# A change to a kernel

A Trainium2 kernel in Tile. Each change is traced through the code before it is run; then its result is given, and at the end why.

## The inputs

The reference program's inputs, by name, type and shape:

~~~text
x: float32 [2, 1024, 256]
cond_2048: float32 [2, 512]
itok_S_0_1023: int32 [1024]
cond_1024: float32 [2, 256]
mask_BxSx1_fk1: float32 [2, 1024, 1]
mask_BxS_ff1: float32 [2, 1024]
L0_cond_ln_w: float32 [256]
L0_cond_ln_b: float32 [256]
L0_cond_Wq: float32 [256, 256]
L0_cond_bq: float32 [256]
L0_cond_Wk: float32 [256, 256]
L0_cond_bk: float32 [256]
L0_cond_Wv: float32 [256, 256]
L0_cond_bv: float32 [256]
L0_cond_W_emb: float32 [512, 512]
L0_cond_b_emb: float32 [512]
L0_cond_ln2_w: float32 [256]
L0_cond_ln2_b: float32 [256]
L0_cond_W_out: float32 [256, 256]
L0_cond_b_out: float32 [256]
L1_cond_W_ada: float32 [512, 768]
L1_cond_b_ada: float32 [768]
L1_cond_gamma: float32 [256]
L1_cond_beta: float32 [256]
L1_cond_W_in: float32 [256, 1024]
L1_cond_conv_w: float32 [512, 1, 4]
L1_cond_conv_b: float32 [512]
L1_cond_W_xp: float32 [512, 96]
L1_cond_W_dt: float32 [64, 512]
L1_cond_b_dt: float32 [512]
L1_cond_A_log: float32 [512, 16]
L1_cond_D_param: float32 [512]
L1_cond_W_out: float32 [512, 256]
L2_cond_norm1_g: float32 [256]
L2_cond_norm1_b: float32 [256]
L2_cond_norm2_g: float32 [256]
L2_cond_norm2_b: float32 [256]
L2_cond_Wx: float32 [512, 256]
L2_cond_bx: float32 [512]
L2_cond_Wz: float32 [512, 256]
L2_cond_bz: float32 [512]
L2_cond_Wf: float32 [256, 512]
L2_cond_bf: float32 [256]
L2_cond_Wada: float32 [768, 512]
L2_cond_bada: float32 [768]
L2_cond_Wc1: float32 [512, 512]
L2_cond_bc1: float32 [512]
L2_cond_Wc2: float32 [512, 512]
L2_cond_bc2: float32 [512]
L2_cond_Wdbc1: float32 [96, 512]
L2_cond_Wdt1: float32 [512, 64]
L2_cond_bdt1: float32 [512]
L2_cond_Alog1: float32 [512, 16]
L2_cond_Dp1: float32 [512]
L2_cond_Wdbc2: float32 [96, 512]
L2_cond_Wdt2: float32 [512, 64]
L2_cond_bdt2: float32 [512]
L2_cond_Alog2: float32 [512, 16]
L2_cond_Dp2: float32 [512]
L3_cond_norm_w: float32 [256]
L3_cond_norm_b: float32 [256]
L3_cond_q_w: float32 [256, 256]
L3_cond_q_b: float32 [256]
L3_cond_k_w: float32 [256, 256]
L3_cond_k_b: float32 [256]
L3_cond_v_w: float32 [256, 256]
L3_cond_v_b: float32 [256]
L3_cond_emb_w: float32 [512, 512]
L3_cond_emb_b: float32 [512]
L3_cond_sb_norm_w: float32 [256]
L3_cond_sb_norm_b: float32 [256]
L3_cond_out_w: float32 [256, 256]
L3_cond_out_b: float32 [256]
~~~

## The kernel

This version passes the check below.

~~~python
from contextlib import ExitStack
import numpy as np
import concourse.bass as bass
import concourse.tile as tile
from concourse import mybir
from concourse._compat import with_exitstack
from concourse.masks import make_identity
F32 = mybir.dt.float32
I32 = mybir.dt.int32
AF = mybir.ActivationFunctionType
ALU = mybir.AluOpType
AX = mybir.AxisListType
PSUM = bass.MemoryType.PSUM
DRAM = bass.MemoryType.DRAM
P = 128
B, T, D = 2, 1024, 256
NB = T // P
E = 512
NM = E // P
NS = 16
R = 64
TH = 512
HD0 = 32
NG = 4
HD3 = 16
EPS = 1e-5
def _vec(v):
    return np.asarray(v).reshape(-1, P).T
def _mat(w):
    w = np.asarray(w)
    return w.reshape(-1, P, w.shape[1]).transpose(1, 0, 2)
def _per_channel(w):
    w = np.asarray(w).reshape(E, -1)
    return w.reshape(NM, P, -1).transpose(1, 0, 2).reshape(P, -1)
def _flat(*parts):
    return np.concatenate([np.asarray(p).reshape(P, -1) for p in parts], axis=1)
def _tall(w):
    w = np.asarray(w)
    return np.concatenate([w, np.zeros((P - w.shape[0], w.shape[1]), w.dtype)], axis=0)
def _interleave_bc(w):
    w = np.asarray(w)
    bc = w[:, R:].reshape(w.shape[0], 2, NS).transpose(0, 2, 1).reshape(w.shape[0], 2 * NS)
    return np.concatenate([w[:, :R], bc], axis=1)
def _pad_heads(w, at=None):
    w = np.asarray(w)
    w = w.reshape(-1, D // HD3, HD3)
    out = np.zeros((w.shape[0], D // HD3, 32), w.dtype)
    out[:, :, :HD3] = w
    if at is not None:
        out[:, :, HD3 + at] = 1.0
    return out.reshape(w.shape[0], -1)
def _columns(a):
    parts = {
        "ln_w": _vec(a["L0_cond_ln_w"]),
        "ln_b": _vec(a["L0_cond_ln_b"]),
        "bk": _vec(a["L0_cond_bk"]),
        "b_emb": _vec(a["L0_cond_b_emb"]),
        "ln2_w": _vec(a["L0_cond_ln2_w"]),
        "ln2_b": _vec(a["L0_cond_ln2_b"]),
        "b_ada1": _vec(a["L1_cond_b_ada"]),
        "gamma": _vec(a["L1_cond_gamma"]),
        "beta": _vec(a["L1_cond_beta"]),
        "conv_w": _per_channel(a["L1_cond_conv_w"]),
        "conv_b": _vec(a["L1_cond_conv_b"]),
        "bdt_0": _vec(a["L1_cond_b_dt"]),
        "D_0": _vec(a["L1_cond_D_param"]),
        "bz": _vec(a["L2_cond_bz"]),
        "bx": _vec(a["L2_cond_bx"]),
        "norm2_g": _vec(a["L2_cond_norm2_g"]),
        "norm2_b": _vec(a["L2_cond_norm2_b"]),
        "bc1": _vec(a["L2_cond_bc1"]),
        "bc2": _vec(a["L2_cond_bc2"]),
        "bdt_1": _vec(a["L2_cond_bdt1"]),
        "bdt_2": _vec(a["L2_cond_bdt2"]),
        "D_1": _vec(a["L2_cond_Dp1"]),
        "D_2": _vec(a["L2_cond_Dp2"]),
        "norm_w": _vec(a["L3_cond_norm_w"]),
        "norm_b": _vec(a["L3_cond_norm_b"]),
        "q_b": _vec(_pad_heads(np.asarray(a["L3_cond_q_b"])[None], 1)),
        "k_b": _vec(_pad_heads(np.asarray(a["L3_cond_k_b"])[None], 0)),
        "emb_b": _vec(a["L3_cond_emb_b"]),
        "sb_w": _vec(a["L3_cond_sb_norm_w"]),
        "sb_b": _vec(a["L3_cond_sb_norm_b"]),
        "A_0": _per_channel(a["L1_cond_A_log"]),
        "A_1": _per_channel(a["L2_cond_Alog1"]),
        "A_2": _per_channel(a["L2_cond_Alog2"]),
    }
    offs, n = {}, 0
    for k, v in parts.items():
        offs[k] = n
        n += v.shape[1]
    return offs, np.concatenate(list(parts.values()), axis=1)
def _layout(a):
    offs, cols = _columns(a)
    cond = np.asarray(a["cond_2048"])
    masks = [
        np.asarray(a["mask_BxSx1_fk1"]).reshape(B, T),
        np.asarray(a["mask_BxS_ff1"]).reshape(B, T),
    ]
    g = lambda name: np.asarray(a[name])
    arrays = {
        "x": g("x"),
        "idx": g("itok_S_0_1023").reshape(NB, P).T,
        "cond": cond.reshape(B, E // P, P).transpose(2, 1, 0),
        "cols": cols,
        "mask_rows": np.stack(masks),
        "mask_cols": np.concatenate([m.reshape(B * NB, P).T for m in masks], axis=1),
        "rows": np.concatenate(
            [
                g("L0_cond_bq"), g("L0_cond_bv"), g("L0_cond_b_out"),
                g("L1_cond_b_ada")[2 * D :],
                g("L2_cond_norm1_g"), g("L2_cond_norm1_b"), g("L2_cond_bada"), g("L2_cond_bf"),
                g("L3_cond_v_b"), g("L3_cond_out_b"),
            ]
        ),
        "w0": _flat(*(_mat(a[f"L0_cond_{n}"]) for n in ("Wq", "Wk", "Wv", "W_out"))),
        "w1a": _flat(_mat(a["L1_cond_W_in"])),
        "w1b": _flat(
            _mat(_interleave_bc(a["L1_cond_W_xp"])), _tall(a["L1_cond_W_dt"]), _mat(a["L1_cond_W_out"])
        ),
        "w2a": _flat(_mat(g("L2_cond_Wz").T), _mat(g("L2_cond_Wx").T)),
        "w2b": _flat(_mat(g("L2_cond_Wc1").T)),
        "w2c": _flat(_mat(g("L2_cond_Wc2").T)),
        "w2d": _flat(
            _mat(_interleave_bc(g("L2_cond_Wdbc1").T)), _mat(_interleave_bc(g("L2_cond_Wdbc2").T)),
            _tall(g("L2_cond_Wdt1").T), _tall(g("L2_cond_Wdt2").T), _mat(g("L2_cond_Wf").T),
        ),
        "w3a": _flat(_mat(_pad_heads(a["L3_cond_q_w"])), _mat(_pad_heads(a["L3_cond_k_w"]))),
        "w3b": _flat(_mat(a["L3_cond_v_w"]), _mat(a["L3_cond_out_w"])),
        "we0": _flat(_mat(a["L0_cond_W_emb"])),
        "we1": _flat(_mat(a["L1_cond_W_ada"])),
        "we2": _flat(_mat(g("L2_cond_Wada").T)),
        "we3": _flat(_mat(a["L3_cond_emb_w"])),
    }
    return offs, {k: np.ascontiguousarray(v) for k, v in arrays.items()}
@with_exitstack
def blocks_kernel(ctx: ExitStack, tc: tile.TileContext, d: dict, out: bass.AP, offs: dict):
    nc = tc.nc
    keep = ctx.enter_context(tc.tile_pool(name="keep", bufs=1))
    small = ctx.enter_context(tc.tile_pool(name="small", bufs=2))
    dram = ctx.enter_context(tc.tile_pool(name="scratch", bufs=2, space=DRAM))
    x_sb = keep.tile([P, B * NB, D], F32, name="x_sb")
    for b in range(B):
        for h in range(2):
            k0 = b * NB + h * (NB // 2)
            nc.sync.dma_start(
                x_sb[:, k0 : k0 + NB // 2, :],
                d["x"][b, h * TH : (h + 1) * TH, :].rearrange("(k p) d -> p k d", p=P),
            )
    cols = keep.tile([P, d["cols"].shape[1]], F32, name="cols")
    nc.scalar.dma_start(cols, d["cols"])
    cond = keep.tile([P, E // P, B], F32, name="cond")
    nc.scalar.dma_start(cond, d["cond"])
    mcols = keep.tile([P, 2 * B * NB], F32, name="mcols")
    nc.scalar.dma_start(mcols, d["mask_cols"])
    idx = keep.tile([P, NB], I32, name="idx")
    nc.scalar.dma_start(idx, d["idx"])
    ident = keep.tile([P, P], F32, name="ident")
    make_identity(nc, ident)
    def col(name, i=0, n=1):
        return cols[:, offs[name] + i : offs[name] + i + n]
    def load(name, tag, queue=None):
        t = wpool.tile([P, d[name].shape[1]], F32, name=name, tag=tag, bufs=4 if tag == "w8" else 1)
        (queue or nc.sync).dma_start(t, d[name])
        return t
    def bias_rows(pool, at, n, name):
        t = pool.tile([P, n * D], F32, name=name, bufs=1)
        nc.scalar.dma_start(t, d["rows"][at * D : (at + n) * D].partition_broadcast(P))
        return t
    def view(t, at, kb, n):
        return t[:, at : at + kb * n].rearrange("p (k n) -> p k n", n=n)
    a_neg = keep.tile([P, 3, NM, NS], F32, name="a_neg")
    a_flat = a_neg.rearrange("p a m n -> p (a m n)")
    nc.scalar.activation(a_flat, col("A_0", 0, 3 * NM * NS), AF.Exp)
    nc.vector.tensor_scalar(a_flat, a_flat, -1.0, None, ALU.mult)
    def layernorm(dst, src, nb):
        mv = small.tile([P, nb, 2], F32, name="mv")
        for k in range(nb):
            st = small.tile([P, 6], F32, name="st", bufs=4)
            nc.vector.bn_stats(st, src[:, k, :])
            nc.vector.bn_aggr(mv[:, k, :], st)
        rstd = small.tile([P, nb], F32, name="rstd")
        nc.vector.tensor_scalar(rstd, mv[:, :, 1], EPS, None, ALU.add)
        nc.scalar.activation(rstd, rstd, AF.Sqrt)
        nc.vector.reciprocal(rstd, rstd)
        for k in range(nb):
            nc.vector.tensor_scalar(
                dst[:, k, :], src[:, k, :], mv[:, k, 0:1], rstd[:, k : k + 1], ALU.subtract, ALU.mult
            )
    def to_features(src, evac):
        for kb in range(2):
            for h in range(2):
                ps = mm.tile([P, TH], F32, name="ps")
                for i in range(4):
                    nc.tensor.transpose(
                        ps[:, i * P : (i + 1) * P], src[:, h * 4 + i, kb * P : (kb + 1) * P], ident
                    )
                evac(kb, h, ps)
    def half(h):
        return slice(h * TH, (h + 1) * TH)
    def affine(dst, w, b):
        def evac(kb, h, ps):
            nc.scalar.activation(dst[:, kb, half(h)], ps, AF.Identity, bias=b(kb), scale=w(kb))
        return evac
    def linear_f(w, m0, nm, src, kbs, evac, rows=P):
        for m in range(nm):
            for h in range(2):
                ps = mm.tile([P, TH], F32, name="ps")
                for kb in range(kbs):
                    nc.tensor.matmul(
                        ps[:rows, :],
                        lhsT=w[:, kb, m0 + m * rows : m0 + (m + 1) * rows],
                        rhs=src[:, kb, half(h)],
                        start=kb == 0,
                        stop=kb == kbs - 1,
                    )
                evac(m, h, ps[:rows, :])
    def linear_t(w, src, kbs, evac):
        for k in range(0, NB, 2):
            ps = mm.tile([P, TH], F32, name="ps")
            for j in range(2):
                for kb in range(kbs):
                    nc.tensor.matmul(
                        ps[:, j * D : (j + 1) * D],
                        lhsT=src[:, kb, (k + j) * P : (k + j + 1) * P],
                        rhs=w[:, kb, :],
                        start=kb == 0,
                        stop=kb == kbs - 1,
                    )
            evac(k, ps.rearrange("p (j n) -> p j n", j=2))
    def over(row, n):
        return row.unsqueeze(1).to_broadcast([P, n, D])
    def add_residual(b, bias):
        def evac(k, ps):
            t = work.tile([P, 2, D], F32, name="res", bufs=3)
            nc.vector.tensor_tensor(t, ps, over(bias, 2), ALU.add)
            xs = x_sb[:, b * NB + k : b * NB + k + 2, :]
            nc.gpsimd.tensor_tensor(xs, xs, t, ALU.add)
        return evac
    def add_gated(b, gate, src_of):
        def evac(k, ps):
            t = work.tile([P, 2, D], F32, name="res", bufs=3)
            nc.vector.tensor_tensor(t, src_of(k, ps), over(gate, 2), ALU.mult)
            xs = x_sb[:, b * NB + k : b * NB + k + 2, :]
            nc.gpsimd.tensor_tensor(xs, xs, t, ALU.add)
        return evac
    sc = keep.tile([P, E // P, B], F32, name="sc")
    nc.scalar.activation(sc, cond, AF.Silu)
    mods = {
        n: (keep.tile([P, 2, B], F32, name=f"mod_w{n}"), keep.tile([P, 2, B], F32, name=f"mod_b{n}"))
        for n in (0, 1, 3)
    }
    gate1 = keep.tile([P, B, D], F32, name="gate1")
    gate2 = keep.tile([P, B, D], F32, name="gate2")
    w1m = keep.tile([P, B, D], F32, name="w1m")
    b1m = keep.tile([P, B, D], F32, name="b1m")
    def conditioning(pool):
        scb = pool.tile([P, E // P, B, P], F32, name="scb")
        nc.vector.tensor_copy(scb, sc.unsqueeze(3).to_broadcast([P, E // P, B, P]))
        we = {}
        for n in (0, 1, 2, 3):
            t = pool.tile([P, d[f"we{n}"].shape[1]], F32, name=f"we{n}")
            nc.sync.dma_start(t, d[f"we{n}"])
            we[n] = t.rearrange("p (k n) -> p k n", k=E // P)
        r1 = bias_rows(pool, 3, 1, "r1")
        r2 = bias_rows(pool, 4, 5, "r2")
        def as_columns(n, bias, scale_at, shift_at, w, b):
            ps = mm.tile([P, TH], F32, name="ps")
            for m in range(4):
                for kb in range(E // P):
                    nc.tensor.matmul(
                        ps[:, m * B : (m + 1) * B],
                        lhsT=we[n][:, kb, m * P : (m + 1) * P],
                        rhs=sc[:, kb, :],
                        start=kb == 0,
                        stop=kb == E // P - 1,
                    )
            e = small.tile([P, 4, B], F32, name="e")
            nc.vector.tensor_tensor(
                e,
                ps[:, : 4 * B].rearrange("p (m b) -> p m b", b=B),
                col(bias, 0, 4).unsqueeze(2).to_broadcast([P, 4, B]),
                ALU.add,
            )
            scale, shift = e[:, scale_at : scale_at + 2, :], e[:, shift_at : shift_at + 2, :]
            wm, bm = mods[n]
            cb = lambda name: col(name, 0, 2).unsqueeze(2).to_broadcast([P, 2, B])
            nc.vector.scalar_tensor_tensor(wm, scale, 1.0, cb(w), ALU.add, ALU.mult)
            nc.vector.scalar_tensor_tensor(bm, scale, 1.0, cb(b), ALU.add, ALU.mult)
            nc.vector.tensor_tensor(bm, bm, shift, ALU.add)
        def as_rows(n, b, at, width):
            ps = mm.tile([P, TH], F32, name="ps")
            for kb in range(E // P):
                nc.tensor.matmul(
                    ps[:, :width],
                    lhsT=scb[:, kb, b, :],
                    rhs=we[n][:, kb, at : at + width],
                    start=kb == 0,
                    stop=kb == E // P - 1,
                )
            return ps[:, :width]
        as_columns(0, "b_emb", 0, 2, "ln2_w", "ln2_b")
        as_columns(1, "b_ada1", 2, 0, "gamma", "beta")
        as_columns(3, "emb_b", 0, 2, "sb_w", "sb_b")
        for b in range(B):
            nc.vector.tensor_tensor(gate1[:, b, :], as_rows(1, b, 2 * D, D), r1, ALU.add)
            nc.vector.tensor_tensor(gate2[:, b, :], as_rows(2, b, 2 * D, D), r2[:, 4 * D :], ALU.add)
            ss = pool.tile([P, 2, D], F32, name="ss")
            nc.vector.tensor_tensor(
                ss.rearrange("p a d -> p (a d)"), as_rows(2, b, 0, 2 * D), r2[:, 2 * D : 4 * D], ALU.add
            )
            nc.vector.scalar_tensor_tensor(
                w1m[:, b, :], ss[:, 1, :], 1.0, r2[:, 0:D], ALU.add, ALU.mult
            )
            nc.vector.scalar_tensor_tensor(
                b1m[:, b, :], ss[:, 1, :], 1.0, r2[:, D : 2 * D], ALU.add, ALU.mult
            )
            nc.vector.tensor_tensor(b1m[:, b, :], b1m[:, b, :], ss[:, 0, :], ALU.add)
    def modulated_out(b, y, n, w, bias):
        layernorm(y, y, NB)
        wm, bm = mods[n]
        hT = work.tile([P, 2, T], F32, name="hT", tag="t8")
        def evac(kb, h, ps):
            nc.scalar.activation(
                hT[:, kb, half(h)], ps, AF.Silu, bias=bm[:, kb, b : b + 1], scale=wm[:, kb, b : b + 1]
            )
        to_features(y, evac)
        linear_t(w, hT, 2, add_residual(b, bias))
    def layer0(b):
        xb = x_sb[:, b * NB : (b + 1) * NB, :]
        t8 = lambda name, shape: work.tile(shape, F32, name=name, tag="t8")
        xn = t8("xn", [P, NB, D])
        layernorm(xn, xb, NB)
        xT = t8("xT", [P, 2, T])
        to_features(xn, affine(xT, lambda kb: col("ln_w", kb), lambda kb: col("ln_b", kb)))
        mrow = work.tile([P, T], F32, name="mrow", bufs=2)
        nc.scalar.dma_start(mrow, d["mask_rows"][0, b, :].partition_broadcast(P))
        nc.gpsimd.tensor_scalar(mrow, mrow, -1.0, 1.0, ALU.mult, ALU.add)
        nc.gpsimd.tensor_scalar(mrow, mrow, -1e6, None, ALU.mult)
        kT = t8("kT", [P, 2, T])
        def evac_k(m, h, ps):
            nc.vector.scalar_tensor_tensor(
                kT[:, m, half(h)], ps, col("bk", m), mrow[:, half(h)], ALU.add, ALU.add
            )
        linear_f(wk, 0, 2, xT, 2, evac_k)
        ksum = small.tile([P, 2], F32, name="ksum")
        for m in range(2):
            kmax = small.tile([P, 1], F32, name="kmax")
            nc.vector.tensor_reduce(kmax, kT[:, m, :], AX.X, ALU.max, negate=True)
            nc.scalar.activation(
                kT[:, m, :], kT[:, m, :], AF.Exp, bias=kmax, accum_out=ksum[:, m : m + 1]
            )
        nc.vector.reciprocal(ksum, ksum)
        k = t8("k", [P, NB, D])
        for t in range(0, NB, 2):
            ps = mm.tile([P, TH], F32, name="ps")
            for j in range(2):
                for m in range(2):
                    at = j * D + m * P
                    nc.tensor.transpose(
                        ps[:, at : at + P], kT[:, m, (t + j) * P : (t + j + 1) * P], ident
                    )
            nc.scalar.copy(k[:, t : t + 2, :], ps.rearrange("p (j n) -> p j n", j=2))
        v = t8("v", [P, NB, D])
        def evac_v(t, ps):
            nc.vector.tensor_tensor(v[:, t : t + 2, :], ps, over(bv, 2), ALU.add)
            for j in range(2):
                c = b * NB + t + j
                nc.vector.tensor_scalar(
                    v[:, t + j, :], v[:, t + j, :], mcols[:, c : c + 1], None, ALU.mult
                )
        linear_t(wv, xT, 2, evac_v)
        q = t8("q", [P, NB, D])
        linear_t(
            wq, xT, 2,
            lambda t, ps: nc.vector.tensor_tensor(q[:, t : t + 2, :], ps, over(bq, 2), ALU.add),
        )
        nh = NB * D // HD0
        qh = q.rearrange("p k (h e) -> p (k h) e", e=HD0)
        qmax = small.tile([P, nh], F32, name="qmax")
        nc.vector.tensor_reduce(qmax, qh, AX.X, ALU.max)
        nc.vector.tensor_tensor(qh, qh, qmax.unsqueeze(2).to_broadcast([P, nh, HD0]), ALU.subtract)
        nc.scalar.activation(q, q, AF.Exp)
        qsum = small.tile([P, nh], F32, name="qsum")
        nc.vector.tensor_reduce(qsum, qh, AX.X, ALU.add)
        nc.vector.reciprocal(qsum, qsum)
        nc.gpsimd.tensor_tensor(qh, qh, qsum.unsqueeze(2).to_broadcast([P, nh, HD0]), ALU.mult)
        qT = t8("qT", [P, 2, T])
        to_features(q, lambda kb, h, ps: nc.scalar.copy(qT[:, kb, half(h)], ps))
        att = work.tile([P, 2, P], F32, name="att", bufs=2)
        nc.vector.memset(att, 0.0)
        for m in range(2):
            ps = mm.tile([P, TH], F32, name="ps")
            for t in range(NB):
                nc.tensor.matmul(
                    ps[:, :P],
                    lhsT=k[:, t, m * P : (m + 1) * P],
                    rhs=v[:, t, m * P : (m + 1) * P],
                    start=t == 0,
                    stop=t == NB - 1,
                )
            for j in range(P // HD0):
                s = slice(j * HD0, (j + 1) * HD0)
                nc.vector.tensor_scalar(att[s, m, s], ps[s, s], ksum[s, m : m + 1], None, ALU.mult)
        y = t8("y", [P, NB, D])
        for t in range(0, NB, 2):
            ps = mm.tile([P, TH], F32, name="ps")
            for j in range(2):
                for m in range(2):
                    at = j * D + m * P
                    nc.tensor.matmul(
                        ps[:, at : at + P],
                        lhsT=qT[:, m, (t + j) * P : (t + j + 1) * P],
                        rhs=att[:, m, :],
                        start=True,
                        stop=True,
                    )
            nc.scalar.copy(y[:, t : t + 2, :], ps.rearrange("p (j n) -> p j n", j=2))
        modulated_out(b, y, 0, wo, bo)
    def ssm(n, u, w_dbc, w_dt, finish):
        dbc = work.tile([R + 2 * NS, T], F32, name="dbc", bufs=1)
        linear_f(
            w_dbc, 0, 1, u, NM,
            lambda m, h, ps: nc.scalar.copy(dbc[:, half(h)], ps),
            rows=R + 2 * NS,
        )
        bc_d = dram.tile([2 * NS, T], F32, name="bc_d")
        nc.sync.dma_start(bc_d, dbc[R:, :])
        dt = work.tile([P, NM, T], F32, name="dt", tag="big")
        dtu = work.tile([P, NM, T], F32, name="dtu", tag="big")
        for pair in range(0, NM, 2):
            ex = work.tile([P, 2, T], F32, name="ex", tag="t8")
            for i in range(2):
                m = pair + i
                for h in range(2):
                    ps = mm.tile([P, TH], F32, name="ps")
                    nc.tensor.matmul(
                        ps, lhsT=w_dt[:R, m * P : (m + 1) * P], rhs=dbc[:R, half(h)], start=True, stop=True
                    )
                    nc.scalar.activation(ex[:, i, half(h)], ps, AF.Abs, bias=col(f"bdt_{n}", m))
                    nc.vector.tensor_scalar(
                        dt[:, m, half(h)], ps, col(f"bdt_{n}", m), 0.0, ALU.add, ALU.max
                    )
            lg = dtu[:, pair : pair + 2, :]
            nc.scalar.activation(ex, ex, AF.Exp, scale=-1.0)
            nc.scalar.activation(lg, ex, AF.Ln, bias=1.0)
            for i in range(2):
                m = pair + i
                lost = work.tile([P, T], F32, name="lost", tag="t4")
                nc.vector.tensor_scalar(lost, ex[:, i, :], 1.0, 1.0, ALU.add, ALU.subtract)
                nc.gpsimd.tensor_tensor(lost, ex[:, i, :], lost, ALU.subtract)
                nc.gpsimd.tensor_tensor(lost, lg[:, i, :], lost, ALU.add)
                nc.vector.tensor_tensor(dt[:, m, :], dt[:, m, :], lost, ALU.add)
                nc.gpsimd.tensor_tensor(dtu[:, m, :], dt[:, m, :], u[:, m, :], ALU.mult)
        last = small.tile([P, NS, NM], F32, name="last")
        for h in range(2):
            ys = [accp.tile([P, TH], F32, name="acc") for _ in range(NM)]
            for s in range(NS):
                if s % 2 == 0:
                    bc = work.tile([P, 4, TH], F32, name="bc", bufs=2)
                    nc.sync.dma_start(bc, bc_d[2 * s : 2 * s + 4, half(h)].partition_broadcast(P))
                for m in range(NM):
                    da = work.tile([P, TH], F32, name="da", bufs=3)
                    nc.scalar.activation(
                        da, dt[:, m, half(h)], AF.Exp, scale=a_neg[:, n, m, s : s + 1]
                    )
                    st = work.tile([P, TH], F32, name="state", bufs=4)
                    nc.gpsimd.tensor_tensor(st, dtu[:, m, half(h)], bc[:, 2 * (s % 2), :], ALU.mult)
                    nc.vector.tensor_tensor_scan(
                        st, da, st, 0.0 if h == 0 else last[:, s, m : m + 1], ALU.mult, ALU.add
                    )
                    if h == 0:
                        nc.scalar.copy(last[:, s, m : m + 1], st[:, TH - 1 : TH])
                    nc.vector.tensor_tensor(st, st, bc[:, 2 * (s % 2) + 1, :], ALU.mult)
                    nc.tensor.matmul(ys[m], lhsT=ident, rhs=st, start=s == 0, stop=s == NS - 1)
            for m in range(NM):
                finish(m, h, ys[m])
    def layer1(b, xd):
        xg = work.tile([P, NB, D], F32, name="xg", tag="t8")
        for k in range(NB):
            gather(xg[:, k, :], xd, k)
        layernorm(xg, xg, NB)
        hT = work.tile([P, 2, T], F32, name="hT", tag="t8")
        wm, bm = mods[1]
        to_features(
            xg, affine(hT, lambda kb: wm[:, kb, b : b + 1], lambda kb: bm[:, kb, b : b + 1])
        )
        w_in = view(w1a, 0, 2, 2 * E)
        xm = work.tile([P, NM, T], F32, name="xm", tag="big")
        sz = work.tile([P, NM, T], F32, name="sz", tag="big")
        raw = {}
        def evac_x(m, h, ps):
            if h == 0:
                raw[m] = work.tile([P, 3 + T], F32, name="raw", tag="t4")
                nc.vector.memset(raw[m][:, :3], 0.0)
            nc.scalar.copy(raw[m][:, 3 + h * TH : 3 + (h + 1) * TH], ps)
            if h == 0:
                return
            cw = lambda k: col("conv_w", 4 * m + k)
            acc = work.tile([P, T], F32, name="conv", tag="t4")
            nc.vector.tensor_scalar(acc, raw[m][:, 3:], cw(3), col("conv_b", m), ALU.mult, ALU.add)
            for k in range(3):
                nc.vector.scalar_tensor_tensor(
                    acc, raw[m][:, k : k + T], cw(k), acc, ALU.mult, ALU.add
                )
            nc.scalar.activation(xm[:, m, :], acc, AF.Silu)
        linear_f(w_in, 0, NM, hT, 2, evac_x)
        linear_f(
            w_in, E, NM, hT, 2,
            lambda m, h, ps: nc.scalar.activation(sz[:, m, half(h)], ps, AF.Silu),
        )
        nx = NM * (R + 2 * NS)
        def finish(m, h, ps):
            o = xm[:, m, half(h)]
            nc.vector.scalar_tensor_tensor(o, o, col("D_0", m), ps, ALU.mult, ALU.add)
            nc.vector.tensor_tensor(o, o, sz[:, m, half(h)], ALU.mult)
        ssm(0, xm, view(w1b, 0, NM, R + 2 * NS), w1b[:, nx : nx + E], finish)
        y = work.tile([P, NB, D], F32, name="y1", tag="t8")
        yd = dram.tile([T, D], F32, name="yd")
        def evac_y(k, ps):
            nc.scalar.copy(y[:, k : k + 2, :], ps)
        linear_t(view(w1b, nx + E, NM, D), xm, NM, evac_y)
        nc.sync.dma_start(yd.rearrange("(k p) d -> p k d", p=P), y)
        yg = work.tile([P, NB, D], F32, name="yg", tag="t8")
        for k in range(NB):
            gather(yg[:, k, :], yd, k)
        evac = add_gated(b, gate1[:, b, :], lambda k, _: yg[:, k : k + 2, :])
        for k in range(0, NB, 2):
            evac(k, None)
    def gather(dst, src, k):
        nc.gpsimd.indirect_dma_start(
            out=dst,
            out_offset=None,
            in_=src,
            in_offset=bass.IndirectOffsetOnAxis(ap=idx[:, k : k + 1], axis=0),
            bounds_check=T - 1,
            oob_is_err=False,
        )
    def layer2(b):
        xb = x_sb[:, b * NB : (b + 1) * NB, :]
        skip = work.tile([P, NB, D], F32, name="skip", tag="t8")
        layernorm(skip, xb, NB)
        nc.gpsimd.tensor_tensor(skip, skip, over(w1m[:, b, :], NB), ALU.mult)
        nc.vector.tensor_tensor(skip, skip, over(b1m[:, b, :], NB), ALU.add)
        evac = add_gated(b, gate2[:, b, :], lambda _, t: t)
        for k in range(0, NB, 2):
            t = work.tile([P, 2, D], F32, name="sb", tag="res", bufs=3)
            nc.gpsimd.tensor_tensor(t, skip[:, k : k + 2, :], over(bf, 2), ALU.add)
            evac(k, t)
        layernorm(skip, skip, NB)
        xT = work.tile([P, 2, T], F32, name="xT", tag="t8")
        to_features(skip, affine(xT, lambda kb: col("norm2_g", kb), lambda kb: col("norm2_b", kb)))
        mz = work.tile([P, NM, T], F32, name="mz", tag="big")
        linear_f(
            view(w2a, 0, 2, E), 0, NM, xT, 2,
            lambda m, h, ps: nc.vector.tensor_scalar(
                mz[:, m, half(h)], ps, col("bz", m), None, ALU.add
            ),
        )
        z1 = work.tile([P, NM, T], F32, name="z1", tag="big")
        z2 = work.tile([P, NM, T], F32, name="z2", tag="big")
        linear_f(
            view(w2b, 0, NM, E), 0, NM, mz, NM,
            lambda m, h, ps: nc.scalar.activation(
                z1[:, m, half(h)], ps, AF.Identity, bias=col("bc1", m)
            ),
        )
        linear_f(
            view(w2c, 0, NM, E), 0, NM, mz, NM,
            lambda m, h, ps: nc.vector.tensor_scalar(
                z2[:, m, half(1 - h)][:, ::-1], ps, col("bc2", m), None, ALU.add
            ),
        )
        nx, at = NM * (R + 2 * NS), 2 * NM * (R + 2 * NS)
        def finish_of(z, n):
            def finish(m, h, ps):
                o = z[:, m, half(h)]
                nc.vector.scalar_tensor_tensor(o, o, col(f"D_{n}", m), ps, ALU.mult, ALU.add)
            return finish
        ssm(1, z1, view(w2d, 0, NM, R + 2 * NS), w2d[:, at : at + E], finish_of(z1, 1))
        ssm(2, z2, view(w2d, nx, NM, R + 2 * NS), w2d[:, at + E : at + 2 * E], finish_of(z2, 2))
        def evac_x(m, h, ps):
            act = work.tile([P, TH], F32, name="act", tag="da", bufs=3)
            nc.scalar.activation(act, ps, AF.Silu, bias=col("bx", m))
            o = z1[:, m, half(h)]
            nc.vector.tensor_tensor(o, o, z2[:, m, half(1 - h)][:, ::-1], ALU.add)
            nc.gpsimd.tensor_tensor(o, o, act, ALU.mult)
        linear_f(view(w2a, 2 * E, 2, E), 0, NM, xT, 2, evac_x)
        linear_t(
            view(w2d, at + 2 * E, NM, D), z1, NM, add_gated(b, gate2[:, b, :], lambda _, ps: ps)
        )
    def attention_inputs(b):
        xb = x_sb[:, b * NB : (b + 1) * NB, :]
        xn = work.tile([P, NB, D], F32, name="xn", tag="t8")
        layernorm(xn, xb, NB)
        xT = work.tile([P, 2, T], F32, name="xT", tag="t8")
        to_features(xn, affine(xT, lambda kb: col("norm_w", kb), lambda kb: col("norm_b", kb)))
        mrow = work.tile([1, T], F32, name="mrow3", bufs=1)
        nc.scalar.dma_start(mrow, d["mask_rows"][1, b : b + 1, :])
        nc.vector.tensor_scalar(mrow, mrow, -1.0, 1.0, ALU.mult, ALU.add)
        nc.vector.tensor_scalar(mrow, mrow, -1e6, None, ALU.mult)
        mrow_d = dram.tile([1, T], F32, name="mrow_d")
        nc.sync.dma_start(mrow_d, mrow)
        def queries_and_keys(g):
            q = work.tile([P, T], F32, name="q3", bufs=3)
            k = work.tile([P, T], F32, name="k3", bufs=3)
            linear_f(
                view(w3a, 2 * E, 2, E), g * P, 1, xT, 2,
                lambda m, h, ps: nc.scalar.activation(
                    k[:, half(h)], ps, AF.Identity, bias=col("k_b", g)
                ),
            )
            for j in range(4):
                r = 32 * j + HD3 + 1
                nc.sync.dma_start(k[r : r + 1, :], mrow_d)
            linear_f(
                view(w3a, 0, 2, E), g * P, 1, xT, 2,
                lambda m, h, ps: nc.vector.tensor_scalar(
                    q[:, half(h)], ps, col("q_b", g), None, ALU.add
                ),
            )
            return q, k
        vp = vps[b]
        def evac_v(t, ps):
            tmp = work.tile([P, 2, D], F32, name="res", bufs=3)
            nc.vector.tensor_tensor(tmp, ps, over(bv3, 2), ALU.add)
            for j in range(2):
                c = (B + b) * NB + t + j
                nc.gpsimd.tensor_scalar(
                    vp[:, t + j, :, :HD3],
                    tmp[:, j, :].rearrange("p (h e) -> p h e", e=HD3),
                    mcols[:, c : c + 1], None, ALU.mult,
                )
        linear_t(view(w3b, 0, 2, D), xT, 2, evac_v)
        y = work.tile([P, NB, D], F32, name="y3", bufs=2)
        return queries_and_keys, vp, y
    def maxima(q, k, negm, half_max):
        for t in range(NB):
            for h in range(2):
                for jp in range(2):
                    s = scp.tile([P, 2, TH], F32, name="s")
                    for i in range(2):
                        r = slice(64 * jp + 32 * i, 64 * jp + 32 * i + 32)
                        nc.tensor.matmul(
                            s[:, i, :], lhsT=q[r, t * P : (t + 1) * P], rhs=k[r, half(h)],
                            start=True, stop=True,
                        )
                    nc.vector.tensor_reduce(
                        half_max[:, h, t, 2 * jp : 2 * jp + 2], s, AX.X, ALU.max, negate=True
                    )
                    yield
        nc.vector.tensor_tensor(
            negm[:, :, :, HD3], half_max[:, 0, :, :], half_max[:, 1, :, :], ALU.min
        )
        for h in range(2):
            ps = mm.tile([P, TH], F32, name="ps")
            for i in range(4):
                nc.tensor.transpose(
                    ps[:, i * P : (i + 1) * P],
                    negm[:, 4 * h + i, :, :].rearrange("p a e -> p (a e)"),
                    ident,
                )
            nc.vector.tensor_tensor(q[:, half(h)], q[:, half(h)], ps, ALU.add)
    def weighted(q, k, vp, y, g):
        for h in range(2):
            av = accp.tile([P, TH], F32, name="av")
            for t in range(NB):
                ps = []
                for jp in (1, 0):
                    s = scp.tile([P, 2, TH], F32, name="s")
                    for i in range(2):
                        r = slice(64 * jp + 32 * i, 64 * jp + 32 * i + 32)
                        nc.tensor.matmul(
                            s[:, i, :], lhsT=k[r, t * P : (t + 1) * P], rhs=q[r, half(h)],
                            start=True, stop=True,
                        )
                    p = work.tile([P, 2, TH], F32, name="p", bufs=6)
                    nc.scalar.activation(p, s, AF.Exp)
                    ps.insert(0, p)
                    if jp == 1:
                        yield
                for j in range(4):
                    nc.tensor.matmul(
                        av[32 * j : 32 * j + 32, :], lhsT=vp[:, t, 4 * g + j, :],
                        rhs=ps[j // 2][:, j % 2, :], start=t == 0, stop=t == NB - 1,
                    )
                yield
            avs = work.tile([P, TH], F32, name="avs", bufs=2)
            nc.vector.tensor_copy(avs, av)
            ps = mm.tile([P, TH], F32, name="ps")
            for i in range(4):
                nc.tensor.transpose(ps[:, i * P : (i + 1) * P], avs[:, i * P : (i + 1) * P], ident)
            pv = ps.rearrange("p (t j e) -> p t j e", j=4, e=32)
            rs = small.tile([P, 4, 4], F32, name="rs")
            nc.vector.reciprocal(rs, pv[:, :, :, HD3])
            for i in range(4):
                nc.vector.tensor_tensor(
                    y[:, 4 * h + i, 64 * g : 64 * (g + 1)].rearrange("p (j e) -> p j e", e=HD3),
                    pv[:, i, :, :HD3],
                    rs[:, i, :].unsqueeze(2).to_broadcast([P, 4, HD3]),
                    ALU.mult,
                )
    def together(*steps):
        steps = list(steps)
        while steps:
            steps = [s for s in steps if next(s, steps) is not steps]
    def layer3(negms, half_maxs):
        parts = [attention_inputs(b) for b in range(B)]
        groups = [(b, g) for b in range(B) for g in range(NG)]
        def first_pass(n):
            b, g = groups[n]
            qk.append(parts[b][0](g))
            return maxima(*qk[n], negms[n % 2], half_maxs[n % 2])
        qk = []
        together(first_pass(0))
        for n, (b, g) in enumerate(groups):
            steps = [first_pass(n + 1)] if n + 1 < len(groups) else []
            together(*steps, weighted(*qk[n], *parts[b][1:], g))
            if g == NG - 1:
                modulated_out(b, parts[b][2], 3, view(w3b, 2 * D, 2, D), bo3)
                nc.sync.dma_start(
                    out[b].rearrange("(k p) d -> p k d", p=P), x_sb[:, b * NB : (b + 1) * NB, :]
                )
    with ExitStack() as first:
        wpool = first.enter_context(tc.tile_pool(name="weights", bufs=1))
        w0 = load("w0", "w8")
        wq, wk, wv, wo = (view(w0, i * 2 * D, 2, D) for i in range(4))
        w1a = load("w1a", "w8")
        w1b = load("w1b", "w8")
        mm = first.enter_context(tc.tile_pool(name="mm", bufs=4, space=PSUM))
        accp = first.enter_context(tc.tile_pool(name="acc", bufs=4, space=PSUM))
        xds = []
        with tc.tile_pool(name="setup", bufs=1) as setup, tc.tile_pool(name="work0", bufs=8) as work:
            r0 = bias_rows(work, 0, 3, "r0")
            bq, bv, bo = (r0[:, i * D : (i + 1) * D] for i in range(3))
            conditioning(setup)
            for b in range(B):
                layer0(b)
                xd = dram.tile([T, D], F32, name="xd")
                nc.sync.dma_start(
                    xd.rearrange("(k p) d -> p k d", p=P), x_sb[:, b * NB : (b + 1) * NB, :]
                )
                xds.append(xd)
        w2a = load("w2a", "w8")
        w2d = load("w2d", "w11")
        w2b = load("w2b", "w8")
        with tc.tile_pool(name="work1", bufs=2) as t8p:
            work = _Tags(t8p, {"t8": 2, "t4": 3, "big": 4})
            for b in range(B):
                layer1(b, xds[b])
            bf = bias_rows(t8p, 9, 1, "bf")
            w2c = load("w2c", "w8")
            for b in range(B):
                layer2(b)
    with ExitStack() as last_layer:
        accp = last_layer.enter_context(tc.tile_pool(name="av3", bufs=2, space=PSUM))
        scp = last_layer.enter_context(tc.tile_pool(name="s3", bufs=3, space=PSUM))
        mm = _Banks(scp)
        t8p = last_layer.enter_context(tc.tile_pool(name="work3", bufs=1))
        work = _Tags(t8p, {"t8": 4})
        wpool = t8p
        w3a = load("w3a", "w3a")
        w3b = load("w3b", "w3b")
        r3 = bias_rows(t8p, 10, 2, "r3")
        bv3, bo3 = r3[:, :D], r3[:, D:]
        vps, negms, half_maxs = [], [], []
        for i in range(2):
            t = t8p.tile([P, NB, D // HD3, 32], F32, name=f"vp{i}")
            nc.gpsimd.memset(t, 0.0)
            nc.gpsimd.memset(t[:, :, :, HD3 : HD3 + 1], 1.0)
            vps.append(t)
            t = t8p.tile([P, NB, 4, 32], F32, name=f"negm{i}")
            nc.gpsimd.memset(t, 0.0)
            negms.append(t)
            half_maxs.append(t8p.tile([P, 2, NB, 4], F32, name=f"half_max{i}"))
        layer3(negms, half_maxs)
class _Banks:
    def __init__(self, pool):
        self.pool = pool
    def tile(self, shape, dtype, *, name):
        return self.pool.tile([P, 2, TH], dtype, name="s")[:, 0, :]
class _Tags:
    def __init__(self, pool, bufs):
        self.pool, self.bufs = pool, bufs
    def tile(self, shape, dtype, *, name, tag="", bufs=None):
        return self.pool.tile(shape, dtype, name=name, tag=tag, bufs=bufs or self.bufs.get(tag))
def kernel(**inputs):
    import concourse.bacc as bacc
    from concourse.bass_utils import run_bass_kernel_spmd as run
    offs, arrays = _layout(inputs)
    nc = bacc.Bacc("TRN2", target_bir_lowering=False, num_devices=1)
    drams = {
        k: nc.dram_tensor(f"in_{k}", v.shape, mybir.dt.from_np(v.dtype), kind="ExternalInput").ap()
        for k, v in arrays.items()
    }
    out = nc.dram_tensor("out_x", (B, T, D), F32, kind="ExternalOutput").ap()
    with tile.TileContext(nc) as tc:
        blocks_kernel(tc, drams, out, offs)
    r = run(nc, [{f"in_{k}": v for k, v in arrays.items()}], core_ids=[0])
    return r.results[0]["out_x"]
~~~

## The check

Each version is built for the chip and then run in the instruction-level simulator with its race detector on. The run must end, and the outputs must be finite and agree with the reference within bounds. A version can fail by a data race, a semaphore race, a deadlock, NaN or inf, wrong values, a read of memory that it has not written, or a refusal by the build. The simulator fills memory that was never written with NaN and refuses most reads of bytes that still belong to an earlier tile. Tile gives a tile its slot at its first write; tiles of one tag take their slots in the order in which the code first writes them, while other ready work may be reordered; a deadlock over slots is found when the kernel is built.

## Change 1, to the kernel above

~~~diff
--- before.py
+++ after.py
@@ -10,6 +10,8 @@
 AF = mybir.ActivationFunctionType
 ALU = mybir.AluOpType
 AX = mybir.AxisListType
+PE, ACT = mybir.EngineType.PE, mybir.EngineType.Activation
+DVE, POOL = mybir.EngineType.DVE, mybir.EngineType.Pool
 PSUM = bass.MemoryType.PSUM
 DRAM = bass.MemoryType.DRAM
 P = 128
@@ -37,10 +39,6 @@
 def _tall(w):
     w = np.asarray(w)
     return np.concatenate([w, np.zeros((P - w.shape[0], w.shape[1]), w.dtype)], axis=0)
-def _interleave_bc(w):
-    w = np.asarray(w)
-    bc = w[:, R:].reshape(w.shape[0], 2, NS).transpose(0, 2, 1).reshape(w.shape[0], 2 * NS)
-    return np.concatenate([w[:, :R], bc], axis=1)
 def _pad_heads(w, at=None):
     w = np.asarray(w)
     w = w.reshape(-1, D // HD3, HD3)
@@ -116,13 +114,13 @@
         "w0": _flat(*(_mat(a[f"L0_cond_{n}"]) for n in ("Wq", "Wk", "Wv", "W_out"))),
         "w1a": _flat(_mat(a["L1_cond_W_in"])),
         "w1b": _flat(
-            _mat(_interleave_bc(a["L1_cond_W_xp"])), _tall(a["L1_cond_W_dt"]), _mat(a["L1_cond_W_out"])
+            _mat(a["L1_cond_W_xp"]), _tall(a["L1_cond_W_dt"]), _mat(a["L1_cond_W_out"])
         ),
         "w2a": _flat(_mat(g("L2_cond_Wz").T), _mat(g("L2_cond_Wx").T)),
         "w2b": _flat(_mat(g("L2_cond_Wc1").T)),
         "w2c": _flat(_mat(g("L2_cond_Wc2").T)),
         "w2d": _flat(
-            _mat(_interleave_bc(g("L2_cond_Wdbc1").T)), _mat(_interleave_bc(g("L2_cond_Wdbc2").T)),
+            _mat(g("L2_cond_Wdbc1").T), _mat(g("L2_cond_Wdbc2").T),
             _tall(g("L2_cond_Wdt1").T), _tall(g("L2_cond_Wdt2").T), _mat(g("L2_cond_Wf").T),
         ),
         "w3a": _flat(_mat(_pad_heads(a["L3_cond_q_w"])), _mat(_pad_heads(a["L3_cond_k_w"]))),
@@ -160,7 +158,7 @@
     def col(name, i=0, n=1):
         return cols[:, offs[name] + i : offs[name] + i + n]
     def load(name, tag, queue=None):
-        t = wpool.tile([P, d[name].shape[1]], F32, name=name, tag=tag, bufs=4 if tag == "w8" else 1)
+        t = wpool.tile([P, d[name].shape[1]], F32, name=name, tag=tag, bufs=3 if tag == "w8" else 1)
         (queue or nc.sync).dma_start(t, d[name])
         return t
     def bias_rows(pool, at, n, name):
@@ -424,10 +422,19 @@
             lambda m, h, ps: nc.scalar.copy(dbc[:, half(h)], ps),
             rows=R + 2 * NS,
         )
-        bc_d = dram.tile([2 * NS, T], F32, name="bc_d")
-        nc.sync.dma_start(bc_d, dbc[R:, :])
+        c_d = dram.tile([NS, T], F32, name="c_d")
+        nc.sync.dma_start(c_d, dbc[R + NS :, :])
+        bT = work.tile([P, NB, 2 * NS], F32, name="bT", bufs=1)
+        ps = mm.tile([P, TH], F32, name="ps")
+        for i in range(NB):
+            nc.tensor.transpose(
+                ps[:, i * 2 * NS : (i + 1) * 2 * NS],
+                dbc[R:, i * P : (i + 1) * P],
+                ident[R : R + 2 * NS, R : R + 2 * NS],
+            )
+        nc.scalar.copy(bT.rearrange("p i n -> p (i n)"), ps[:, : NB * 2 * NS])
         dt = work.tile([P, NM, T], F32, name="dt", tag="big")
-        dtu = work.tile([P, NM, T], F32, name="dtu", tag="big")
+        dtuT = work.tile([P, NB, E], F32, name="dtuT", tag="big")
         for pair in range(0, NM, 2):
             ex = work.tile([P, 2, T], F32, name="ex", tag="t8")
             for i in range(2):
@@ -441,40 +448,90 @@
                     nc.vector.tensor_scalar(
                         dt[:, m, half(h)], ps, col(f"bdt_{n}", m), 0.0, ALU.add, ALU.max
                     )
-            lg = dtu[:, pair : pair + 2, :]
             nc.scalar.activation(ex, ex, AF.Exp, scale=-1.0)
-            nc.scalar.activation(lg, ex, AF.Ln, bias=1.0)
+            losts = []
             for i in range(2):
-                m = pair + i
                 lost = work.tile([P, T], F32, name="lost", tag="t4")
                 nc.vector.tensor_scalar(lost, ex[:, i, :], 1.0, 1.0, ALU.add, ALU.subtract)
                 nc.gpsimd.tensor_tensor(lost, ex[:, i, :], lost, ALU.subtract)
-                nc.gpsimd.tensor_tensor(lost, lg[:, i, :], lost, ALU.add)
+                losts.append(lost)
+            nc.scalar.activation(ex, ex, AF.Ln, bias=1.0)
+            for i in range(2):
+                m, lost = pair + i, losts[i]
+                nc.gpsimd.tensor_tensor(lost, ex[:, i, :], lost, ALU.add)
                 nc.vector.tensor_tensor(dt[:, m, :], dt[:, m, :], lost, ALU.add)
-                nc.gpsimd.tensor_tensor(dtu[:, m, :], dt[:, m, :], u[:, m, :], ALU.mult)
+                nc.gpsimd.tensor_tensor(lost, dt[:, m, :], u[:, m, :], ALU.mult)
+                for h in range(2):
+                    ps = mm.tile([P, TH], F32, name="ps")
+                    for k in range(4):
+                        at = (4 * h + k) * P
+                        nc.tensor.transpose(ps[:, k * P : (k + 1) * P], lost[:, at : at + P], ident)
+                    nc.scalar.copy(
+                        dtuT[:, 4 * h : 4 * h + 4, m * P : (m + 1) * P],
+                        ps.rearrange("p (k e) -> p k e", k=4),
+                    )
         last = small.tile([P, NS, NM], F32, name="last")
-        for h in range(2):
-            ys = [accp.tile([P, TH], F32, name="acc") for _ in range(NM)]
-            for s in range(NS):
-                if s % 2 == 0:
-                    bc = work.tile([P, 4, TH], F32, name="bc", bufs=2)
-                    nc.sync.dma_start(bc, bc_d[2 * s : 2 * s + 4, half(h)].partition_broadcast(P))
-                for m in range(NM):
-                    da = work.tile([P, TH], F32, name="da", bufs=3)
-                    nc.scalar.activation(
-                        da, dt[:, m, half(h)], AF.Exp, scale=a_neg[:, n, m, s : s + 1]
-                    )
-                    st = work.tile([P, TH], F32, name="state", bufs=4)
-                    nc.gpsimd.tensor_tensor(st, dtu[:, m, half(h)], bc[:, 2 * (s % 2), :], ALU.mult)
-                    nc.vector.tensor_tensor_scan(
-                        st, da, st, 0.0 if h == 0 else last[:, s, m : m + 1], ALU.mult, ALU.add
-                    )
-                    if h == 0:
-                        nc.scalar.copy(last[:, s, m : m + 1], st[:, TH - 1 : TH])
-                    nc.vector.tensor_tensor(st, st, bc[:, 2 * (s % 2) + 1, :], ALU.mult)
-                    nc.tensor.matmul(ys[m], lhsT=ident, rhs=st, start=s == 0, stop=s == NS - 1)
-            for m in range(NM):
-                finish(m, h, ys[m])
+        slots = [(h, s, m) for h in range(2) for s in range(NS) for m in range(NM)]
+        bxT, cb, da, bx, st, hc, ys = {}, {}, {}, {}, {}, {}, {}
+        def scaled(h, s, m):
+            t = bxT[h, s, m] = work.tile([P, E], F32, name="bxT", bufs=7)
+            nc.scalar.activation(
+                t, dtuT[:, 4 * h + m, :], AF.Identity, scale=bT[:, 4 * h + m, s : s + 1]
+            )
+            if m == 0:
+                cb[h, s] = work.tile([P, TH], F32, name="cb", bufs=3)
+                nc.sync.dma_start(cb[h, s], c_d[s, half(h)].partition_broadcast(P))
+        def decay(h, s, m):
+            t = da[h, s, m] = work.tile([P, TH], F32, name="da", bufs=4)
+            nc.scalar.activation(t, dt[:, m, half(h)], AF.Exp, scale=a_neg[:, n, m, s : s + 1])
+        def turned(h, s, m):
+            t = bx[h, s, m] = mm.tile([P, TH], F32, name="ps")
+            for i in range(4):
+                nc.tensor.transpose(
+                    t[:, i * P : (i + 1) * P], bxT[h, s, i][:, m * P : (m + 1) * P], ident
+                )
+        def scan(h, s, m):
+            if m == 0:
+                st[h, s] = work.tile([P, NM, TH], F32, name="state", bufs=2)
+            t = st[h, s]
+            nc.vector.tensor_tensor_scan(
+                t[:, m, :], da.pop((h, s, m)), bx.pop((h, s, m)),
+                0.0 if h == 0 else last[:, s, m : m + 1], ALU.mult, ALU.add,
+            )
+            if h == 0 and m == NM - 1:
+                nc.vector.tensor_copy(last[:, s, :], t[:, :, TH - 1])
+        def weighted_state(h, s, m):
+            t = hc[h, s, m] = work.tile([P, TH], F32, name="hc", bufs=4)
+            nc.gpsimd.tensor_tensor(t, st[h, s][:, m, :], cb[h, s], ALU.mult)
+        def summed(h, s, m):
+            if s == 0 and m == 0:
+                ys[h] = [accp.tile([P, TH], F32, name="acc") for _ in range(4)]
+            for i in range(4):
+                nc.tensor.matmul(
+                    ys[h][i][:, m * P : (m + 1) * P], lhsT=hc[h, s, m][:, i * P : (i + 1) * P],
+                    rhs=ident, is_transpose=True, start=s == 0 and m == 0,
+                    stop=s == NS - 1 and m == NM - 1,
+                )
+            if s == NS - 1 and m == NM - 1:
+                yT = [work.tile([P, E], F32, name="yT", tag="bxT", bufs=7) for _ in range(4)]
+                for i in range(4):
+                    if i % 2:
+                        nc.scalar.copy(yT[i], ys[h][i])
+                    else:
+                        nc.vector.tensor_copy(yT[i], ys[h][i])
+                for j in range(NM):
+                    ps = mm.tile([P, TH], F32, name="ps")
+                    for i in range(4):
+                        nc.tensor.transpose(
+                            ps[:, i * P : (i + 1) * P], yT[i][:, j * P : (j + 1) * P], ident
+                        )
+                    finish(j, h, ps)
+        stages = [(scaled, 7), (decay, 3), (turned, 2), (scan, 0), (weighted_state, 0), (summed, -2)]
+        with tc.manual_schedule(engines={PE, ACT, DVE, POOL}):
+            for at in range(-7, len(slots) + 2):
+                for stage, ahead in stages:
+                    if 0 <= at + ahead < len(slots):
+                        stage(*slots[at + ahead])
     def layer1(b, xd):
         xg = work.tile([P, NB, D], F32, name="xg", tag="t8")
         for k in range(NB):
@@ -580,7 +637,7 @@
         ssm(1, z1, view(w2d, 0, NM, R + 2 * NS), w2d[:, at : at + E], finish_of(z1, 1))
         ssm(2, z2, view(w2d, nx, NM, R + 2 * NS), w2d[:, at + E : at + 2 * E], finish_of(z2, 2))
         def evac_x(m, h, ps):
-            act = work.tile([P, TH], F32, name="act", tag="da", bufs=3)
+            act = work.tile([P, TH], F32, name="act", tag="da", bufs=4)
             nc.scalar.activation(act, ps, AF.Silu, bias=col("bx", m))
             o = z1[:, m, half(h)]
             nc.vector.tensor_tensor(o, o, z2[:, m, half(1 - h)][:, ::-1], ALU.add)
~~~

### Trace

1. The diff, in order.
   - Engine-name constants are added.
   - `_interleave_bc` is removed, so the B columns come first, then C, in `w1b` and `w2d`.
   - Tag `w8` goes from 4 to 3 slots.
   - In `ssm`, `bc_d` becomes `c_d` [16, T]. New `bT` holds eight PE transposes. `dtu` becomes `dtuT` [P, NB, E] in tag `big`.
   - `lost`, `ex` and `Ln` are reordered, and `lost` is transposed into `dtuT`.
   - The state loop becomes six stages over 128 slots under `manual_schedule`. Its tags are `bxT` 7, `cb` 3, `da` 4, `state` 2, `hc` 4, `ps` 4 banks and `acc` 4 banks.
   - `yT` takes `tag="bxT", bufs=7`.
   - `act` takes 4 slots of `da`.

2. Are the B and C indices right? `dbc` rows 64..79 are B and 80..95 are C, since R = 64 and NS = 16. `c_d` is loaded from `dbc[R + NS :, :]`, which is rows 80..95, 16 rows. `bT[:, i, s]` with s below 16 picks B at token i*128+p. The operand `dbc[R:, ...]` and `ident[R : R + 2 * NS, ...]` both start at partition 64 and span 32. The output is [128, 32] at column 32i, and eight blocks give 256 columns of one bank. Each write starts a fresh group and nothing accumulates, so cleared bits leave the data in place. This closes.

3. Does the reordered softplus keep its value? `lost` takes (ex+1)-1, then ex-lost, before `nc.scalar.activation(ex, ex, AF.Ln, bias=1.0)` overwrites `ex`. Afterwards Ln + lost is added to `dt`, as before. `lost` then becomes dt*u. For m=3, h=1, k=3 the transpose reads tokens 896..1023 and lands in `dtuT[:, 7, 384:512]`. Two `lost` tiles are live in the three `t4` slots. The values agree.

4. Does GpSimd ever read PSUM? `weighted_state` reads `st` and `cb`, both SBUF. The scan on Vector reads one PSUM tensor, `bx`, and one SBUF tensor, `da`. The Trainium skill's PSUM page allows one PSUM tensor input on that engine. `scaled` uses a [P, 1] scale from `bT`. These operands are legal.

5. Does the `acc` accumulation start properly? Bank `ys[h][i]` gets `start` only at s=0, m=0. That clears the whole bank's bits, by the Trainium skill's PSUM page. Slots m=1..3 at s=0 find clear bits and overwrite; from s=1 set bits add. The last slot is s=15, m=3. The page says 1- and 2-byte transposes never accumulate and that an fp32 one sets the bit; these are fp32. Whether an fp32 transpose adds is not stated outright, so a small doubt remains on values.

6. Do the `w8` slots close? `w0`, `w1a`, `w1b` take three. `w2a` follows `w0` after layer 0, `w2b` follows `w1a` after layer 1's input projections, and `w2c` follows `w1b`. The sync queue is not in the manual set, so other sync transfers can be placed ahead of the waiting load. No cycle arises.

7. SBUF space in bytes during `work1`: net change in `ssm` tags is +39936 (`bxT` 14336, `cb` 6144, `hc` 8192, `state` +8192, `da` +2048, `bT` 1024) less `bc` 16384 and `w8` 8192, so +15360. The sum over pools is about 225 thousand bytes, roughly 220 KiB. This is below the 224 KiB active and above the approximate 208 KiB usable figure. The printed lines do not show how much of the scratch the builder actually reserves, so a refusal for space is a real possibility but is not settled here.

8. Does the `bxT` rotation run in the steady state? Slot number q = 64h + 4s + m. Iteration `at` issues scaled(at+7), decay(at+3), turned(at+2), scan(at), weighted(at), summed(at-2). turned(q) reads the four `bxT` of its group, so a group is released only after its fourth `turned`.
   - First trip: scaled(0) at at=-7. scaled(7) at at=0 needs an eighth tile, so it waits for turned(3), which comes at at=1.
   - turned(3) needs `bxT` 0..3, already written, and the fourth `ps` bank, free. Between scaled(7) and it in code, PE has only turned(2). It runs, and ACT then goes on.
   - Middle trip: scaled(11) waits for turned(7), which needs scan(3) to release a bank. scan(3) needs decay(3), issued on ACT at at=0, before scaled(11). It runs.
   
   The pattern is late by one slot but acyclic.

9. What happens where h=0 ends? summed(63) falls at at=65. Before it in that iteration come scaled(72) and turned(67).
   - turned(67) is the last reader of group 64..67, so those tiles are released.
   - Tiles 68, 69, 70, 71, 72 have been written in code order: five live.
   - `yT = [work.tile([P, E], F32, name="yT", tag="bxT", bufs=7) for _ in range(4)]` asks for four more: 5 + 4 = 9 against 7 slots.
   - `yT[0]` (Vector) and `yT[1]` (ACT) take the last two. `yT[2]` has none.

10. Can any slot open for `yT[2]`? Tiles 68..71 are read by turned(68..71), at at=66..69. Those PE instructions come in code after the transposes at at=65, `ps[:, i * P : (i + 1) * P], yT[i][:, j * P : (j + 1) * P], ident`, which for j=0 need `yT[2]`. `tc.manual_schedule(engines={PE, ACT, DVE, POOL})` names PE, so turned(68) cannot be taken first. Tile 72 is needed still later, by turned(72). `yT[0]` and `yT[1]` are released only after the j=3 transposes, which stand behind the same wait. Hence `yT[2]` waits for turned(71), turned(71) waits for the transposes, and the transposes wait for `yT[2]`: a cycle over slots.

11. Is the sharing by tag real? In `layer2`, `name="sb", tag="res"` shares with tiles of name `res`, and `act` uses `tag="da"`. The name is the default tag, so `yT` does rotate with `bxT`. At h=1, no `scaled` remains after slot 127, so four `yT` fit. Only the middle boundary jams, in the first `ssm` call.

12. Is `last` ordered? scan at h=1 reads `last[:, s, m]`, copied at the end of each s at h=0 on the same engine, and Tile adds the wait. `cb` has three slots for at most three live rows. These are clean.

13. Weighing: the cycle at at=65 holds on any schedule that keeps PE in code order. The space total in step 7 is the main rival, as it could be refused earlier, and the fp32 accumulation is a lesser doubt. The forecast is a slot deadlock found at the build.

Verdict before the run: it deadlocks (chance of passing: 6 in 100).

### Result

The version was refused by the build.

~~~text
ValueError: Not enough space for pool "work1" with 156.09375 kb per partition, max_allocated=0 in MemoryType.SB. There was 143.875 kb per partition left
  Pool allocated at kernel.py:804
  line 855, in kernel: blocks_kernel(tc, drams, out, offs)
~~~

## Trying a fix

Step 7 left space open. Pool `work1` asks 156.09375 kb and 143.875 kb is left: 12.21875 too much. Recounted in KiB: `big` 64, `t8` 16, `state` 16, `bxT` 14, `t4` 12.09375, `da` 8, `hc` 8, `cb` 6, `res` 6, `dbc` 4, `bT` 1, `bf` 1. The change's `name="state", bufs=2`, with [P, NM, TH] tiles, is the largest new cost. Each scan and product uses one quarter, so two [P, TH] tiles serve and return 12. `hc` is live for slots at-2 to at, so three serve and return 2. `bxT` or `da` would need the stage distances moved. Likewise the slot cycle of steps 9 and 10 must go: `yT` fits the 8 KiB `t8` slot that `ex` has left.

~~~diff
--- before.py
+++ after.py
@@ -492,16 +492,14 @@
                 )
         def scan(h, s, m):
-            if m == 0:
-                st[h, s] = work.tile([P, NM, TH], F32, name="state", bufs=2)
-            t = st[h, s]
+            t = st[h, s, m] = work.tile([P, TH], F32, name="state", bufs=2)
             nc.vector.tensor_tensor_scan(
-                t[:, m, :], da.pop((h, s, m)), bx.pop((h, s, m)),
+                t, da.pop((h, s, m)), bx.pop((h, s, m)),
                 0.0 if h == 0 else last[:, s, m : m + 1], ALU.mult, ALU.add,
             )
-            if h == 0 and m == NM - 1:
-                nc.vector.tensor_copy(last[:, s, :], t[:, :, TH - 1])
+            if h == 0:
+                nc.vector.tensor_copy(last[:, s, m : m + 1], t[:, TH - 1 : TH])
         def weighted_state(h, s, m):
-            t = hc[h, s, m] = work.tile([P, TH], F32, name="hc", bufs=4)
-            nc.gpsimd.tensor_tensor(t, st[h, s][:, m, :], cb[h, s], ALU.mult)
+            t = hc[h, s, m] = work.tile([P, TH], F32, name="hc", bufs=3)
+            nc.gpsimd.tensor_tensor(t, st[h, s, m], cb[h, s], ALU.mult)
         def summed(h, s, m):
             if s == 0 and m == 0:
@@ -514,15 +512,15 @@
                 )
             if s == NS - 1 and m == NM - 1:
-                yT = [work.tile([P, E], F32, name="yT", tag="bxT", bufs=7) for _ in range(4)]
+                yT = work.tile([P, 4, E], F32, name="yT", tag="t8")
                 for i in range(4):
                     if i % 2:
-                        nc.scalar.copy(yT[i], ys[h][i])
+                        nc.scalar.copy(yT[:, i, :], ys[h][i])
                     else:
-                        nc.vector.tensor_copy(yT[i], ys[h][i])
+                        nc.vector.tensor_copy(yT[:, i, :], ys[h][i])
                 for j in range(NM):
                     ps = mm.tile([P, TH], F32, name="ps")
                     for i in range(4):
                         nc.tensor.transpose(
-                            ps[:, i * P : (i + 1) * P], yT[i][:, j * P : (j + 1) * P], ident
+                            ps[:, i * P : (i + 1) * P], yT[:, i, j * P : (j + 1) * P], ident
                         )
                     finish(j, h, ps)
~~~

The pool falls by 14 to 142.09375 kb, 1.78125 under the limit. In `layer2`, `xT` keeps one `t8` slot and `yT` takes the other after `ex`, so no later `turned` holds it. scan(q) waits for weighted(q-2) and weighted(q) for summed(q-3), both earlier in code. Remaining risks are another slot cycle that the refusal hid, the `w8` loads waiting on layer 1, and the accumulating fp32 transposes of step 5. The chances still favour a pass. Chance of passing: 80 in 100.

The patched version passed the check.

The run confirms that the patched version builds and passes; it was not run on a chip. It cures the space fault, but no run tested the `yT` or `hc` hunk alone. It gives up slack between engines and the grouped `last` copy.

"The largest new cost" is false: `bxT` adds 14, `state` grows by 8. "Would need the stage distances moved" is false for `da`: with three slots decay(at+3) waits for scan(at), without a cycle. By the printed order it is false for `bxT` too once `yT` has left the tag: with six slots scaled(at+7) waits at the latest for turned(at+4), which needs nothing that ACT does after scaled(at+7). No run tried either.

## Why change 1 failed

The deciding rule is that all open pools must fit one partition. The message gives the space left, and the Trainium skill's SBUF page gives about 208 KiB usable.

Before the change `work1` took 133.09375 KiB of 135.875, a margin of 2.78125. The change's tags add a net 23, and the `w8` slot that it gives up returns only 8.

On a chip. The build refuses this version, so no program exists and nothing reaches a chip.

The trace in hindsight. Step 7 went wrong in its judgement, not in its sum. Its net +15360 bytes and its "about 225 thousand bytes, roughly 220 KiB" are right: `keep` 27488, `small` 2176, weights 35840 and `work1` 159840 make 225344. It then wrote "a real possibility but is not settled here", though the total lay about 12 KiB over the page's approximate usable figure. The same count for the passing kernel gives 209984 bytes, about 205 KiB, so another 15 KiB could not fit under that figure. Step 13 then ranked the slot cycle above a refusal for space.

The cycle of steps 9 and 10 follows from the printed order, but no run showed it. The patched version does not have it: `yT` is one tile in `t8`, so it no longer rotates with `bxT`.

To carry over. When a change adds or enlarges tags in a pool, total all open SBUF pools in bytes against the page's roughly 208 KiB usable, and calibrate with the passing kernel's total. A sum clearly over that figure decides the forecast before any slot order is argued.
